# A change to a kernel

A Trainium2 kernel in Tile for eight cores. Each change is traced through the code before it is run; then its result is given, and at the end why.

## The inputs

From the reference program:

~~~python
kernel_name = 'mk_early_fusion_d1_tok_img1024_r4_0dfabd'
~~~

The reference program's inputs, by name, type and shape, before any split over the cores:

~~~text
x: bfloat16 [16, 3, 128, 128]
txt: bfloat16 [16, 77, 256]
L0_tok_ln1_g: bfloat16 [768]
L0_tok_ln1_b: bfloat16 [768]
L0_tok_W: bfloat16 [256, 768]
L0_tok_b: bfloat16 [256]
L0_tok_ln2_g: bfloat16 [256]
L0_tok_ln2_b: bfloat16 [256]
L0_attn_wq: bfloat16 [256, 256]
L0_attn_bq: bfloat16 [256]
L0_attn_wk: bfloat16 [256, 256]
L0_attn_bk: bfloat16 [256]
L0_attn_wv: bfloat16 [256, 256]
L0_attn_bv: bfloat16 [256]
L0_attn_wp: bfloat16 [256, 256]
L0_attn_bp: bfloat16 [256]
L0_ffn_W1: bfloat16 [8, 256, 512]
L0_ffn_b1: bfloat16 [8, 512]
L0_ffn_W3: bfloat16 [8, 256, 512]
L0_ffn_b3: bfloat16 [8, 512]
L0_ffn_W2: bfloat16 [8, 512, 256]
L0_ffn_b2: bfloat16 [8, 256]
L0_ffn_Wg: bfloat16 [256, 8]
L0_ffn_bg: bfloat16 [8]
L0_ffn_Wf: bfloat16 [256, 256]
L0_ffn_bf: bfloat16 [256]
~~~

## The kernel

This version passes the check below. Parts that the changes do not touch are left out, as marked.

~~~python
import concourse.bass as bass
from concourse import mybir
from concourse.libnrt import (
    PhysicalAddress,
    get_dma_mask_from_physical,
    logical_to_physical_core_id,
)
BF = mybir.dt.bfloat16
F32 = mybir.dt.float32
AF = mybir.ActivationFunctionType
ALU = mybir.AluOpType
AX = mybir.AxisListType
ET = mybir.EngineType
NEG = -1.0e30
NI, NT = 64, 77
T = NI + NT
N2 = 2 * T
CI = (NT, T)
CT = (0, T + NI)
IC = slice(NT, NT + 128)
def input_shard_spec():
    return {
        "x": (("core_a", "core_b", "hbm"), None, None, None),
        "txt": (("core_a", "core_b", "hbm"), None, None),
    }
def kernel(tc, ins, outs):
    nc = tc.nc
    out = outs[0]
    with (
        tc.sbuf_pool(name="cst", bufs=1) as cst,
        tc.sbuf_pool(name="wrk", bufs=3) as wrk,
        tc.tile_pool(name="drm", bufs=1, space=bass.MemoryType.DRAM) as drm,
        tc.tile_pool(name="psp", bufs=4, space=bass.MemoryType.PSUM) as psp,
        tc.tile_pool(name="psa", bufs=4, space=bass.MemoryType.PSUM) as psa,
    ):
        with tc.manual_schedule(engines={ET.PE, ET.Pool, ET.Activation, ET.DVE}):
            Kernel(tc, nc, ins, out, cst, wrk, {"h": psp, "at": psa}, drm).run()
def tcols(ap):
    a = ap[:, 0:NT].rearrange("p (b t) -> p b t", b=1)
    return bass.AP(a.tensor, a.offset, [list(a.ap[0]), [CT[1] - CT[0], 2], list(a.ap[2])])
class Kernel:
    def __init__(self, tc, nc, ins, out, cst, wrk, psp, drm):
        self.tc, self.nc, self.ins, self.out = tc, nc, ins, out
        self.cst, self.wrk, self.psp = cst, wrk, psp
        self.drm = drm
        self.uid = 0
        self.uh0 = None
        self.h1 = {}
        self.ttp, self.p1p = {}, {}
    def ct(self, name, shape, dt=BF):
        return self.cst.tile(shape, dt, name=name)
    def ps(self, tag, dt=F32):
        if dt == F32:
            return self.psp[tag].tile([128, 512], F32, name="ps" + tag, tag=tag)
        return self.psp[tag].tile([128, 1024], BF, name="pb" + tag, tag=tag)
    def rsqrt(self, dst, src, rows):
        nc = self.nc
        nc.scalar.activation(out=dst, in_=src, func=AF.Ln, bias=self.eps[0:rows])
        nc.scalar.activation(out=dst, in_=dst, func=AF.Exp, scale=-0.5)
    def ln_a(self, aps, rows):
        nc, n = self.nc, len(aps)
        self.uid += 1
        st = self.ct(f"st{self.uid}", [rows, n, 6], F32)
        mv = self.ct(f"mv{self.uid}", [rows, n, 2], F32)
        for i, ap in enumerate(aps):
            nc.vector.bn_stats(out=st[:, i, :], in_=ap)
        for i in range(n):
            nc.vector.bn_aggr(out=mv[:, i, :], in_=st[:, i, :])
        return mv
    def ln_b(self, mv, rows, n):
        self.uid += 1
        rs = self.ct(f"rs{self.uid}", [rows, n], F32)
        self.rsqrt(rs[:], mv[:, :, 1], rows)
        return rs
    def ln_b_pool(self, mv, rows, n):
        nc = self.nc
        self.uid += 1
        rs = self.ct(f"rs{self.uid}", [rows, n], F32)
        nc.gpsimd.tensor_scalar(out=rs[:], in0=mv[:, :, 1], scalar1=1e-5, scalar2=None, op0=ALU.add)
        nc.gpsimd.tensor_tensor(out=rs[:], in0=rs[:], in1=self.mhalf[0:rows, 0:n], op=ALU.pow)
        return rs
    def norm(self, dst, src, mv, rs, i):
        self.nc.vector.tensor_scalar(out=dst, in0=src, scalar1=mv[:, i, 0:1], scalar2=rs[:, i:i + 1],
                                     op0=ALU.subtract, op1=ALU.mult)
    def dummies(self, n, p=None, w=256):
        p = p or self.ps("at")
        for _ in range(n):
            self.nc.tensor.matmul(out=p[:, 0:w], lhsT=self.zt[:, 0:128], rhs=self.zt[:, 0:w], start=True, stop=True)
    def brow(self, name, src, n, eng):
        t = self.ct(name, [128, n])
        eng.dma_start(out=t[:], in_=src.rearrange("(o n) -> o n", o=1).broadcast_to([128, n]))
        return t
    def loads(self):
        nc, ins, ct = self.nc, self.ins, self.ct
# ... lines 95 to 100 left out
        XK = self.XK = ct("XK", [96, 16, 128])
# ... lines 102 to 128 left out
        def wload(nm):
            raw[nm] = ct(nm + "_raw", [128, 2, 256])
            nc.sync.dma_start(out=raw[nm][:], in_=ins["L0_attn_" + nm].rearrange("(c p) f -> p c f", p=128))
# ... lines 132 to 168 left out
    def pool_consts(self):
# ... lines 170 to 174 left out
        MT = self.MT = ct("MT", [128, 4, NT])
# ... lines 176 to 178 left out
        MI = self.MI = ct("MI", [128, 4, 64])
        TI = self.TI = ct("TI", [128, 4, 64])
# ... lines 181 to 190 left out
    def pool_consts2(self):
        nc, ct = self.nc, self.ct
        self.gT = ct("gT", [128, N2])
        nc.gpsimd.memset(self.gT[:], 0.0)
        self.recv_i = ct("recv_i", [128, 8, 256])
        self.recv_t = [ct(f"recv_t{b}", [NT, 8, 256]) for b in range(2)]
        self.Gt = ct("Gt", [NT, 2, 128])
        for t in [self.Gt, self.recv_i] + self.recv_t:
            nc.gpsimd.memset(t[:], 0.0)
    def front(self):
        nc, ct, ps, ident, e0, raw = self.nc, self.ct, self.ps, self.ident, self.e0, self.raw
        XK = self.XK
        gbp = ct("gbp", [2, 8, 2, 3, 16])
        gbv = self.gb[:].rearrange("p (y h f c) -> p h f c y", y=16, h=2, f=8)
        self.dummies(9, None, 512)
        gbc1 = ct("gbc1", [96, 8, 2])
        gcf = ct("gcf", [96, 8], F32)
# ... lines 208 to 215 left out
        WT = ct("WT", [96, 8, 256])
        pgb = ps("at", BF)
        txt_sb = self.txt_sb
        for q, (f0, f1) in enumerate(((0, 2), (2, 5), (5, 8))):
# ... lines 220 to 239 left out
        XG = ct("XG", [96, 8, 128])
# ... lines 241 to 247 left out
        mvt = self.ln_a([txt_sb[:, b, :] for b in range(2)], NT)
        pgm, psm = ps("at"), ps("at")
        self.dummies(2, pgm)
        pcs, pe, pcc = ps("h"), ps("h"), ps("h")
# ... lines 252 to 268 left out
        nmu = ct("nmu", [128, 1], F32)
        nc.vector.tensor_scalar(out=nmu[:], in0=psm[:, 0:1], scalar1=-1.0 / 768, scalar2=None, op0=ALU.mult)
        m2 = ct("m2", [128, 1], F32)
        nc.vector.tensor_tensor(out=m2[:], in0=nmu[:], in1=nmu[:], op=ALU.mult)
        va = ct("va", [128, 1], F32)
        nc.vector.tensor_scalar(out=va[:], in0=sq[:], scalar1=m2[:], scalar2=0.0, op0=ALU.subtract, op1=ALU.max)
        accs = ct("accs", [128, 256], F32)
        nc.scalar.copy(out=accs[:], in_=pcs[:, 0:256])
# ... lines 277 to 280 left out
        self.rsqrt(r1[:], va[:], 128)
        u0 = ct("u0", [128, 256], F32)
        nc.vector.scalar_tensor_tensor(out=u0[:], in0=accs[:], scalar=nmu[:], in1=pe[:, 0:256], op0=ALU.mult, op1=ALU.add)
        self.norm(xt_bf[:, 1], txt_sb[:, 1], mvt, rst, 1)
        pxt = ps("at", BF)
        for c in range(2):
            for b in range(2):
# ... lines 288 to 292 left out
        nc.scalar.copy(out=xTt[:].rearrange("p c b t -> p (c b) t"),
                       in_=pxt[:, 0:320].rearrange("p (x t) -> p x t", t=80)[:, :, 0:NT])
        nc.vector.scalar_tensor_tensor(out=y0[:], in0=u0[:], scalar=r1[:], in1=pcc[:, 0:256], op0=ALU.mult, op1=ALU.add)
        pbk = ps("at", BF)
        nc.tensor.transpose(out=pbk[:, 0:36], in_=self.bqk[:].rearrange("p i d -> p (i d)"), identity=ident[0:36, 0:36])
        bqkc = self.bqkc = ct("bqkc", [128, 36], F32)
        mv2 = self.ln_a([y0[:]], 128)
        nc.vector.tensor_copy(out=bqkc[:], in_=pbk[:, 0:36])
        QT = self.QT = ct("QT", [128, 4, N2])
        KT = self.KT = ct("KT", [128, 4, N2])
        self.qk = ((QT, self.wqp, 0), (KT, self.wkp, 32))
        pvt = ps("at")
        self.dummies(3, pvt)
        tps = []
        for gp in range(2):
# ... lines 308 to 318 left out
        def tev(k):
            dst, g, p, gi, c0 = tps[k]
            nc.scalar.activation(out=tcols(dst[:, g]),
                                 in_=p[:, gi * 154:(gi + 1) * 154].rearrange("p (b t) -> p b t", b=2),
                                 func=AF.Identity, bias=bqkc[:, c0 + g:c0 + g + 1])
# ... lines 324 to 342 left out
        self.m0n = ct("m0n", [NT, 2, 4, 4], F32)
        self.m1n = ct("m1n", [NT, 2, 4, 4], F32)
        self.tt_mm(0, 0, 3)
        self.tt_mm(0, 1, 2)
# ... lines 347 to 359 left out
        self.dummies(2, qp[0])
        for p, (dst, w, c0) in zip(qp, self.qk[::-1]):
            wv_ = w[:].rearrange("p c h d -> p c (h d)")
            for g in range(4):
# ... lines 364 to 367 left out
        self.mi_banks = self.masks(self.MI)
        nc.vector.tensor_tensor(out=QT[:, :, IC], in0=qp[1][:].rearrange("p (g t) -> p g t", g=4),
                                in1=bqkc[:, 0:4].rearrange("p (g o) -> p g o", o=1).broadcast_to([128, 4, 128]),
                                op=ALU.add)
        for g in range(4):
            nc.scalar.activation(out=KT[:, g, IC], in_=qp[0][:, g * 128:(g + 1) * 128], func=AF.Identity,
                                 bias=bqkc[:, 32 + g:33 + g])
        pv = ps("at")
        nc.tensor.matmul(out=pv[:, 0:256], lhsT=e0[:], rhs=self.bvr[:], start=True, stop=False)
        for c in range(2):
            nc.tensor.matmul(out=pv[:, 0:256], lhsT=xTi[:, c], rhs=raw["wv"][:, c], start=False, stop=(c == 1))
        nc.scalar.copy(out=self.Vi[:, :, 0:16], in_=pv[:, 0:256].rearrange("p (h d) -> p h d", d=16))
    def tt_mm(self, gp, i, nd):
        nc = self.nc
        p = self.ps("at")
        self.ttp[gp, i] = p
        self.dummies(nd, p)
        r = slice(32 * i, 32 * i + 32)
        nc.tensor.matmul(out=p[:, 0:308], lhsT=self.ident[:], rhs=self.MT[:].rearrange("p x t -> p (x t)"), start=True,
                         stop=False, skip_group_check=True)
        for j in range(2):
            for b in range(2):
                o = (j * 2 + b) * NT
                cols = slice(CT[b], CT[b] + NT)
                nc.tensor.matmul(out=p[0:NT, o:o + NT], lhsT=self.QT[r, gp * 2 + j, cols], rhs=self.KT[r, gp * 2 + j, cols],
                                 start=False, stop=(j == 1 and b == 1), skip_group_check=True, tile_position=(32 * i, 0))
    def tt_red(self, gp, i):
        p = self.ttp[gp, i]
        self.nc.vector.tensor_reduce(out=self.m0n[:, gp, i], in_=p[0:NT, 0:308].rearrange("p (x t) -> p x t", t=NT),
                                     axis=AX.X, op=ALU.max, negate=True)
    def masks(self, mask):
        banks = [self.ps("h" if i < 2 else "at") for i in range(4)]
        for i in range(4):
            self.nc.tensor.matmul(out=banks[i][:, 0:256], lhsT=self.ident[:], rhs=mask[:].rearrange("p g t -> p (g t)"),
                                  start=True, stop=False, skip_group_check=True)
        return banks
    def img_attention(self):
        nc, ct, ps, ident = self.nc, self.ct, self.ps, self.ident
        QT, KT = self.QT, self.KT
        def scores(banks, q, k):
            for g in range(4):
                for b in range(2):
                    kc = slice(b * 64, b * 64 + 64)
                    for i in range(4):
                        r = slice(32 * i, 32 * i + 32)
                        nc.tensor.matmul(out=banks[i][kc, g * 64:(g + 1) * 64], lhsT=q[0][r, g, q[1][b]],
                                         rhs=k[0][r, g, k[1][b]], start=False, stop=(g == 3 and b == 1),
                                         skip_group_check=True, tile_position=(32 * i, b * 64))
        full = [slice(CI[b], CI[b] + 64) for b in range(2)]
        loc = [slice(b * 64, b * 64 + 64) for b in range(2)]
        banks = self.mi_banks
        scores(banks, (QT, full), (KT, full))
        self.tt_mm(0, 2, 0)
        for i in range(4):
            nc.vector.tensor_reduce(out=self.NMi[:, :, i, 16], in_=banks[i][:, 0:256].rearrange("p (g t) -> p g t", g=4),
                                    axis=AX.X, op=ALU.max, negate=True)
        pq = [ps("h"), ps("h")]
        QI2 = ct("QI2", [128, 4, 128])
        for k in range(2):
            nc.tensor.matmul(out=pq[k][:, 0:256], lhsT=ident[:], rhs=QT[:, 2 * k:2 * k + 2, IC], start=True, stop=False,
                             skip_group_check=True)
        self.tt_red(0, 2)
# ... lines 430 to 436 left out
        nc.vector.tensor_copy(out=QI2[:, 2:4], in_=pq[1][:, 0:256].rearrange("p (g t) -> p g t", g=2))
        scores(banks, (KT, full), (QI2, loc))
        self.tt_mm(1, 0, 0)
        self.tt_red(0, 3)
# ... lines 441 to 445 left out
        PI = ct("PI", [128, 4, 4, 64])
# ... lines 447 to 450 left out
        for i in range(4):
            for g in range(4):
                h = g * 4 + i
                for b in range(2):
                    r = slice(b * 64, (b + 1) * 64)
                    nc.tensor.matmul(out=po[r, h * 17:(h + 1) * 17], lhsT=PI[r, i, g], rhs=self.Vi[r, h],
                                     start=(i == 0 and g == 0), stop=(i == 3 and g == 3), skip_group_check=True)
        hip = ps("h")
        hi = hip[:, 0:256]
        nc.tensor.matmul(out=hi, lhsT=ident[:], rhs=self.H0h[:], start=True, stop=False)
        nc.tensor.matmul(out=hi, lhsT=ident[:], rhs=self.H0l[:], start=False, stop=False)
        nc.tensor.matmul(out=hi, lhsT=self.e0[:], rhs=self.bpr[:], start=False, stop=False)
        self.p1_mm(0, (0, 1, 2, 3))
        Oi = ct("Oi", [128, 256])
        v = po[:, 0:272].rearrange("p (h d) -> p h d", d=17)
# ... lines 466 to 470 left out
        for c in range(2):
            nc.tensor.transpose(out=pt[:, c * 128:(c + 1) * 128], in_=Oi[:, c * 128:(c + 1) * 128], identity=ident[:])
        self.p1_red(0, 0)
        self.dummies(3, po)
        OTi = ct("OTi", [128, 2, 128])
        nc.vector.tensor_copy(out=OTi[:], in_=pt[:, 0:256].rearrange("p (c t) -> p c t", c=2))
        self.p1_red(0, 1)
        for c in range(2):
            nc.tensor.matmul(out=hi, lhsT=OTi[:, c], rhs=self.raw["wp"][:, c], start=False, stop=(c == 1))
# ... lines 480 to 482 left out
        rs = self.ln_b(mv, 128, 1)
        self.p1_red(0, 2)
        self.p1_red(0, 3)
        self.uh0 = ps("h")
        self.dummies(4, self.uh0)
# ... lines 488 to 494 left out
        for c in range(2):
            nc.tensor.transpose(out=pt[:, c * 128:(c + 1) * 128], in_=ni[:, c * 128:(c + 1) * 128], identity=ident[:])
        self.q2_pe0(0, "h")
        self.q2_pe(0)
        XTi = self.XTi = ct("XTi", [128, 2, 128])
        nc.vector.tensor_copy(out=XTi[:], in_=pt[:, 0:256].rearrange("p (c t) -> p c t", c=2))
        nc.scalar.copy(out=self.QT2[:, 0:4], in_=self.q2p[:, 0:308].rearrange("p (x t) -> p x t", t=NT))
        for i in range(1, 4):
            self.tt_red(1, i)
    def router_pe(self, tiles, rows, n, tag="at"):
        nc = self.nc
        pl = self.ps(tag)
        for t in range(n):
            o = pl[0:rows, t * 8:(t + 1) * 8]
            nc.tensor.matmul(out=o, lhsT=self.e0[:, 0:rows], rhs=self.bgr[:], start=(t == 0), stop=False,
                             skip_group_check=True)
            for c in range(2):
                nc.tensor.matmul(out=o, lhsT=tiles(t, c), rhs=self.Wg[:, c], start=False, stop=(c == 1),
                                 skip_group_check=True)
        return pl
    def router(self, name, pl, rows, n, tanh=False, mid=None):
        nc, ct = self.nc, self.ct
        L = pl[0:rows, 0:n * 8].rearrange("p (t e) -> p t e", e=8)
        M8 = ct("M8" + name, [rows, n, 8], F32)
        for t in range(n):
            nc.vector.max(out=M8[:, t], in_=L[:, t])
        D = ct("D" + name, [rows, n, 8], F32)
        nc.vector.tensor_tensor(out=D[:], in0=L, in1=M8[:, :, 0:1].broadcast_to([rows, n, 8]), op=ALU.subtract)
        E_ = ct("E" + name, [rows, n, 8], F32)
        if not tanh:
            nc.scalar.activation(out=E_[:], in_=D[:], func=AF.Exp)
        msk = ct("msk" + name, [rows, n, 8], F32)
        nc.vector.tensor_tensor(out=msk[:], in0=L, in1=M8[:, :, 1:2].broadcast_to([rows, n, 8]), op=ALU.is_ge)
        if tanh:
            th = ct("th" + name, [rows, n, 8], F32)
            nc.scalar.activation(out=th[:], in_=D[:], func=AF.Tanh, scale=0.5)
            if mid:
                mid()
            dn = ct("dn" + name, [rows, n, 8], F32)
            nc.vector.tensor_scalar(out=dn[:], in0=th[:], scalar1=-1.0, scalar2=1.0, op0=ALU.mult, op1=ALU.add)
            nc.vector.reciprocal(out=dn[:], in_=dn[:])
            nc.vector.scalar_tensor_tensor(out=E_[:], in0=th[:], scalar=1.0, in1=dn[:], op0=ALU.add, op1=ALU.mult)
        return E_, msk
    def gates(self, name, E_, msk, rows, n):
        nc, ct, ps = self.nc, self.ct, self.ps
        sm = ct("sm" + name, [rows, n, 1], F32)
        nc.vector.tensor_reduce(out=sm[:], in_=E_[:], axis=AX.X, op=ALU.add)
        Em = ct("Em" + name, [rows, n, 8], F32)
        nc.vector.tensor_tensor(out=Em[:], in0=E_[:], in1=msk[:], op=ALU.mult)
        rsm = ct("rsm" + name, [rows, n, 1], F32)
        nc.vector.reciprocal(out=rsm[:], in_=sm[:])
        G = self.Gt if name == "t" else ct("G" + name, [rows, n, 8])
        nc.vector.tensor_tensor(out=G[:, :, 0:8], in0=Em[:], in1=rsm[:].broadcast_to([rows, n, 8]), op=ALU.mult)
        self.G = G
    def gates2_pe(self, rows, n, tag="at"):
        nc, ps, G = self.nc, self.ps, self.G
        pg = self.pg = ps(tag, BF)
        for t in range(n):
            nc.tensor.transpose(out=pg[0:G.shape[2], t * 128:t * 128 + rows], in_=G[:, t], identity=self.ident[0:rows, 0:rows])
    def gates2_cp(self, rows, n, blocks, cp):
        nc, pg = self.nc, self.pg
        for t in range(n):
            cp(out=self.gT[0:8, blocks[t]:blocks[t] + rows], in_=pg[0:8, t * 128:t * 128 + rows])
    def l1(self, e, XT, n, ms, hh, mid=None, b1=False):
        nc = self.nc
        pp = [self.uh0 or self.ps("h")]
        self.uh0 = None
        for k, w in enumerate((self.W1, self.W3)):
            if k:
                if mid:
                    mid(pp[0])
                pp.append(self.ps("h"))
            if b1 and k == 0:
                r0 = e * 4 + ms[0]
                sel = self.ident[:, r0:r0 + len(ms)].rearrange("p (m o) -> p m o", o=1)
                nc.tensor.matmul(out=pp[0][:, 0:len(ms) * n].rearrange("p (m t) -> p m t", t=n), lhsT=self.b13r[:],
                                 rhs=sel.broadcast_to([128, len(ms), n]), start=True, stop=False, skip_group_check=True)
            for q, m in enumerate(ms):
                for c in range(2):
                    nc.tensor.matmul(out=pp[k][:, q * n:(q + 1) * n], lhsT=w[e][:, c, m * 128:(m + 1) * 128], rhs=XT[c],
                                     start=(c == 0 and not (b1 and k == 0)), stop=(c == 1), skip_group_check=True)
        return pp, e, n, ms, hh
    def l1ev(self, args):
        self.l1ev_act(args)
        self.l1ev_dve(args)
    def l1ev_act(self, args, part=None):
        nc = self.nc
        pp, e, n, ms, hh = args
        for q, m in enumerate(ms):
            if part and m not in part:
                continue
            a = self.h1[e, m, n] = self.wrk.tile([128, 160], BF, name="h1s", bufs=12)
            nc.scalar.activation(out=a[:, 0:n], in_=pp[0][:, q * n:(q + 1) * n], func=AF.Identity,
                                 bias=self.b13[:, 0, e, m:m + 1])
    def l1ev_act1(self, args):
        nc = self.nc
        pp, e, n, ms, hh = args
        w = len(ms)
        a = self.wrk.tile([128, 4, 160], BF, name="h1w", bufs=3)
        nc.scalar.copy(out=a[:, 0:w, 0:n], in_=pp[0][:, 0:w * n].rearrange("p (m t) -> p m t", t=n))
        for q, m in enumerate(ms):
            self.h1[e, m, n] = a[:, q]
    def l1ev_dve(self, args, part=None):
        nc = self.nc
        pp, e, n, ms, hh = args
        for q, m in enumerate(ms):
            if part and m not in part:
                continue
            a = self.h1.pop((e, m, n), None)
            if a is None:
                a = self.wrk.tile([128, 160], BF, name="h1s", bufs=12)
                nc.vector.tensor_scalar(out=a[:, 0:n], in0=pp[0][:, q * n:(q + 1) * n],
                                        scalar1=self.b13[:, 0, e, m:m + 1], scalar2=None, op0=ALU.add)
            nc.vector.scalar_tensor_tensor(out=hh[:, m, 0:n], in0=pp[1][:, q * n:(q + 1) * n],
                                           scalar=self.b13[:, 1, e, m:m + 1], in1=a[:, 0:n], op0=ALU.add, op1=ALU.mult)
    def silu(self, hh, n):
        s_ = self.wrk.tile([128, 4, 160], BF, name="hsil", bufs=5)
        self.nc.scalar.activation(out=s_[:, :, 0:n], in_=hh[:, :, 0:n], func=AF.Silu)
        return s_
    def gate(self, e, s_, n, gb, eng):
        hg = self.wrk.tile([128, 4, 160], BF, name="hg", bufs=6)
        eng.tensor_tensor(out=hg[:, :, 0:n], in0=s_[:, :, 0:n], in1=gb[:, e:e + 1].broadcast_to([128, 4, n]),
                          op=ALU.mult)
        return hg
    def l2(self, e, hg, n, mix):
        nc = self.nc
        for oc in range(2):
            for m in range(4):
                nc.tensor.matmul(out=mix[oc], lhsT=self.W2[e][:, m, oc * 128:(oc + 1) * 128],
                                 rhs=hg[:, m, 0:n], start=False, stop=(e == 7 and m == 3), skip_group_check=True)
    def l2_txt(self, e, hg, mix, bs):
        nc = self.nc
        for oc in range(2):
            for m in range(4):
                for b in bs:
                    nc.tensor.matmul(out=mix[b][:, oc * NT:(oc + 1) * NT], lhsT=self.W2[e][:, m, oc * 128:(oc + 1) * 128],
                                     rhs=hg[:, m, b * NT:(b + 1) * NT], start=False, stop=(e == 7 and m == 3),
                                     skip_group_check=True)
    def mix_init(self, mix, cols_list):
        nc = self.nc
        for oc in range(2):
            o0 = 0
            for k, cols in enumerate(cols_list):
                w = cols.stop - cols.start
                nc.tensor.matmul(out=mix[oc][:, o0:o0 + w], lhsT=self.be2[:, oc * 128:(oc + 1) * 128],
                                 rhs=self.gT[:, cols], start=(k == 0 and self.fresh(mix, oc)), stop=False,
                                 skip_group_check=True)
                o0 += w
    def fresh(self, mix, oc):
        return oc == 0 or mix[0].tensor is not mix[1].tensor
    def p1_mm(self, gp, ii, nd=0):
        nc = self.nc
        for i in ii:
            self.p1p[gp, i] = self.ps("at")
        self.dummies(nd, self.p1p[gp, ii[0]])
        for j in range(2):
            g = gp * 2 + j
            for b in range(2):
                for i in ii:
                    r = slice(32 * i, 32 * i + 32)
                    o = (j * 2 + b) * 64
                    nc.tensor.matmul(out=self.p1p[gp, i][0:NT, o:o + 64], lhsT=self.QT[r, g, CT[b]:CT[b] + NT],
                                     rhs=self.KT[r, g, CI[b]:CI[b] + 64], start=(j == 0 and b == 0),
                                     stop=(j == 1 and b == 1), skip_group_check=True, tile_position=(32 * i, 0))
    def p1_red(self, gp, i):
        self.nc.vector.tensor_reduce(out=self.m1n[:, gp, i],
                                     in_=self.p1p[gp, i][0:NT, 0:256].rearrange("p (x t) -> p x t", t=64), axis=AX.X,
                                     op=ALU.max, negate=True)
    def q2_mm(self, gp):
        nc = self.nc
        for b in range(2):
            nc.vector.tensor_tensor(
                out=self.NMt[:, b, gp * 2:gp * 2 + 2, :, 16].rearrange("p j i -> p i j"),
                in0=self.m0n[:, gp].rearrange("p i (j b) -> p i j b", b=2)[:, :, :, b],
                in1=self.m1n[:, gp].rearrange("p i (j b) -> p i j b", b=2)[:, :, :, b], op=ALU.min)
    def q2_pe0(self, gp, tag="at"):
        nc, ident = self.nc, self.ident
        p = self.q2p = self.ps(tag)
        for j in range(2):
            g = gp * 2 + j
            for b in range(2):
                o = (j * 2 + b) * NT
                nc.tensor.matmul(out=p[:, o:o + NT], lhsT=ident[:], rhs=self.QT[:, g, CT[b]:CT[b] + NT],
                                 start=(j == 0 and b == 0), stop=False, skip_group_check=True)
    def q2_pe(self, gp):
        nc, ident, p = self.nc, self.ident, self.q2p
        for j in range(2):
            g = gp * 2 + j
            for b in range(2):
                o = (j * 2 + b) * NT
                nc.tensor.matmul(out=p[:, o:o + NT], lhsT=self.NMt[:, b, g].rearrange("p i d -> p (i d)"),
                                 rhs=ident[0:NT, 0:NT], start=False, stop=(j == 1 and b == 1), skip_group_check=True)
    def q2_cp(self, gp):
        self.nc.vector.tensor_copy(out=self.QT2[:, gp * 4:gp * 4 + 4], in_=self.q2p[:, 0:308].rearrange("p (x t) -> p x t", t=NT))
    def p2(self, gp, ii, tags):
        nc = self.nc
        pj = {}
        for i, tag in zip(ii, tags):
            pj[i] = self.ps(tag)[:, 0:462].rearrange("p (j x) -> p j x", j=2)
        for j in range(2):
            g = gp * 2 + j
            for b in range(2):
                for i in ii:
                    r = slice(32 * i, 32 * i + 32)
                    nc.tensor.matmul(out=pj[i][b * 64:(b + 1) * 64, j, 0:NT], lhsT=self.KT[r, g, CI[b]:CI[b] + 64],
                                     rhs=self.QT2[r, g * 2 + b], start=True, stop=True, skip_group_check=True,
                                     tile_position=(32 * i, b * 64))
        for j in range(2):
            g = gp * 2 + j
            for b in range(2):
                for i in ii:
                    r = slice(32 * i, 32 * i + 32)
                    nc.tensor.matmul(out=pj[i][0:NT, j, (1 + b) * NT:(2 + b) * NT], lhsT=self.KT[r, g, CT[b]:CT[b] + NT],
                                     rhs=self.QT2[r, g * 2 + b], start=True, stop=True,
                                     skip_group_check=True, tile_position=(32 * i, 0))
        for i in ii:
            P = self.PT[:, gp, i]
            nc.scalar.activation(out=P[:, :, 0:NT], in_=pj[i][:, :, 0:NT], func=AF.Exp, scale=0.25)
            nc.scalar.activation(out=P[0:NT, :, NT:3 * NT], in_=pj[i][0:NT, :, NT:3 * NT], func=AF.Exp, scale=0.25)
            v = P[0:NT, :, NT:3 * NT].rearrange("p j (b t) -> p j b t", b=2)
            nc.gpsimd.affine_select(out=v, in_=v, pattern=[[0, 2], [0, 2], [1, NT]], compare_op=ALU.is_ge, fill=0.0, base=0,
                                    channel_multiplier=-1)
    def pv(self, gp):
        nc = self.nc
        po = self.po
        hs = [(g, i) for g in range(gp * 2, gp * 2 + 2) for i in range(4)]
        for g, i in hs:
            h = g * 4 + i
            for b in range(2):
                r = slice(b * 64, (b + 1) * 64)
                nc.tensor.matmul(out=po[b][:, h * 17:(h + 1) * 17], lhsT=self.PT[r, g // 2, i, g % 2, 0:128],
                                 rhs=self.Vi[r, h], start=(h == 0), stop=False, skip_group_check=True)
        for b in range(2):
            for g, i in hs:
                h = g * 4 + i
                nc.tensor.matmul(out=po[b][:, h * 17:(h + 1) * 17],
                                 lhsT=self.PT[0:NT, g // 2, i, g % 2, (1 + b) * NT:(1 + b) * NT + 128],
                                 rhs=self.Vt[:, b, h], start=False, stop=(h == 15), skip_group_check=True)
    def pv_norm(self):
        nc, po = self.nc, self.po
        self.Ot = self.ct("Ot", [NT, 2, 256])
        vs = [p[0:NT, 0:272].rearrange("p (h d) -> p h d", d=17) for p in po]
        rrs = [self.ct(f"rrt{b}", [NT, 16, 1], F32) for b in range(2)]
        for b in range(2):
            nc.vector.reciprocal(out=rrs[b][:], in_=vs[b][:, :, 16:17])
        for b in range(2):
            v, rr = vs[b], rrs[b]
            nc.vector.tensor_tensor(out=self.Ot[:, b].rearrange("p (h d) -> p h d", d=16), in0=v[:, :, 0:16],
                                    in1=rr[:].broadcast_to([NT, 16, 16]), op=ALU.mult)
    def t_transpose(self, src, name, eng):
        nc = self.nc
        pt = self.ps("at", BF)
        for c in range(2):
            for b in range(2):
# ... lines 749 to 753 left out
        i_ = pt[:, 0:320].rearrange("p (x t) -> p x t", t=80)[:, :, 0:NT]
        if eng == "act":
            nc.scalar.copy(out=o_, in_=i_)
        else:
            nc.vector.tensor_copy(out=o_, in_=i_)
        return dst
    def t_proj0(self):
        nc = self.nc
        p = self.htp = self.ps("at")
        nc.tensor.matmul(out=p[0:NT, :], lhsT=self.ident[0:NT, 0:NT], rhs=self.txt_sb[:].rearrange("p b d -> p (b d)"),
                         start=True, stop=False, skip_group_check=True)
        for b in range(2):
            nc.tensor.matmul(out=p[0:NT, b * 256:(b + 1) * 256], lhsT=self.e0[:, 0:NT], rhs=self.bpr[:], start=False,
                             stop=False, skip_group_check=True)
    def t_proj(self, OTt):
        nc = self.nc
        p = self.htp
        for b in range(2):
            o = p[0:NT, b * 256:(b + 1) * 256]
            for c in range(2):
                nc.tensor.matmul(out=o, lhsT=OTt[:, c, b], rhs=self.raw["wp"][:, c], start=False, stop=(c == 1),
                                 skip_group_check=True)
    def run(self):
        nc, tc, ct, ps = self.nc, self.tc, self.ct, self.ps
        self.loads()
        self.pool_consts()
        self.QT2 = ct("QT2", [128, 8, NT])
        self.PT = ct("PT", [128, 2, 4, 2, 2 * NT + 128])
        nc.gpsimd.memset(self.PT[64:128, :, :, :, NT:128], 0.0)
        nc.gpsimd.memset(self.PT[0:NT, :, :, :, 3 * NT:2 * NT + 128], 0.0)
        self.front()
        self.img_attention()
        self.pool_consts2()
        XTi = self.XTi
        xi = [XTi[:, c] for c in range(2)]
        hI = [ct(f"hI{e}", [128, 4, 128]) for e in range(8)]
        def l1i(e, mid=None, b1=False):
            return self.l1(e, xi, 128, range(4), hI[e], mid, b1)
        ev = self.l1ev
        act, dve = self.l1ev_act, self.l1ev_dve
        sI, hI_g, hT, hg, sT = {}, {}, {}, {}, {}
        gbi = ct("gbi", [128, 8, 128])
        gbt = ct("gbt", [128, 8, 154])
        def si(e):
            sI[e] = self.silu(hI[e], 128)
        def gi(e):
            hI_g[e] = self.gate(e, sI.pop(e), 128, gbi, nc.gpsimd)
        def l2i(e):
            self.l2(e, hI_g.pop(e), 128, mixi)
        def spread(dst, cols_list, name):
            n = sum(c.stop - c.start for c in cols_list)
            gd = self.drm.tile([8, n], BF, name=name)
            o = 0
            for c in cols_list:
                w = c.stop - c.start
                nc.sync.dma_start(out=gd[:, o:o + w], in_=self.gT[0:8, c])
                o += w
            nc.sync.dma_start(out=dst[:].rearrange("p e t -> p (e t)"),
                              in_=gd[:].rearrange("(o e) t -> o (e t)", o=1).broadcast_to([128, 8 * n]))
        rl = self.router_pe(lambda t, c: XTi[:, c], 128, 1, "h")
        al = (0, 1, 2, 3)
        u0 = l1i(0)
        self.p1_mm(1, al)
        E_, msk = self.router("i", rl, 128, 1)
        act(u0)
        for i in al:
            self.p1_red(1, i)
        self.q2_mm(1)
        def mid1(p_):
            self.p2(0, (0, 1), ("at", "at"))
            self.q2_pe0(1, "h")
        u1 = l1i(1, mid1, True)
        dve(u0)
        self.p2(0, (2, 3), ("at", "at"))
        self.q2_pe(1)
        self.q2_cp(1)
        self.gates("i", E_, msk, 128, 1)
        self.l1ev_act1(u1)
        def mid2(p_):
            self.gates2_pe(128, 1)
            self.gates2_cp(128, 1, [NT], nc.vector.tensor_copy)
            spread(gbi, [IC], "gdi")
            self.p2(1, al, ("at", "at", "h", "at"))
        u2 = l1i(2, mid2, True)
        dve(u1)
        self.t_proj0()
        self.po = [ps("at") for _ in range(2)]
        self.pv(0)
        u3 = l1i(3, lambda p_: self.pv(1))
        si(0)
        gi(0)
        self.l1ev_act1(u2)
        self.pv_norm()
        si(1)
        gi(1)
        dve(u2, (0, 1))
        OTt = self.t_transpose(self.Ot, "OTt", "dve")
        u4 = l1i(4, lambda p_: self.t_proj(OTt))
        dve(u2, (2, 3))
        act(u3)
        dve(u3, (0, 1))
        mv5 = self.ln_a([self.htp[0:NT, b * 256:(b + 1) * 256] for b in range(2)], NT)
        Ht = self.Ht = ct("Ht", [NT, 2, 256], F32)
        for b in range(2):
            nc.scalar.copy(out=Ht[:, b], in_=self.htp[0:NT, b * 256:(b + 1) * 256])
        rs5 = self.ln_b_pool(mv5, NT, 2)
        si(2)
        gi(2)
        dve(u3, (2, 3))
        act(u4)
        nt = ct("nt_bf", [NT, 2, 256])
        for b in range(2):
            self.norm(nt[:, b], Ht[:, b], mv5, rs5, b)
        dve(u4, (0, 1))
        mb = ps("at")
        mixi = [mb[:, 0:128], mb[:, 128:256]]
        self.mix_init(mixi, [IC])
        l2i(0)
        u5 = l1i(5)
        XTt = self.t_transpose(nt, "XTt", "dve")
        l2i(1)
        rl = self.router_pe(lambda t, c: XTt[:, c, t], NT, 2)
        xt = [XTt[:, c].rearrange("p b t -> p (b t)") for c in range(2)]
        def l1t(e, mid=None, aft=None, mid2=None):
            hh = hT[e] = self.wrk.tile([128, 4, 160], BF, name="hh")
            a0 = self.l1(e, xt, 154, (0, 1), hh)
            if mid:
                mid()
            act(a0)
            dve(a0)
            if aft:
                aft()
            if mid2:
                mid2()
            ev(self.l1(e, xt, 154, (2, 3), hh))
        def st(e):
            sT[e] = self.silu(hT.pop(e), 154)
        def gt(e):
            hg[e] = self.gate(e, sT.pop(e), 154, gbt, nc.gpsimd if e in (3, 4, 5) else nc.vector)
        def l2t(e):
            self.l2_txt(e, hg[e], mixt, (0, 1))
        act(u5)
        si(3)
        gi(3)
        dve(u4, (2, 3))
        Et, mskt = self.router("t", rl, NT, 2, tanh=True, mid=lambda: dve(u5))
        hh = hT[0] = self.wrk.tile([128, 4, 160], BF, name="hh")
        t0 = [self.l1(0, xt, 154, (0, 1), hh)]
        l2i(2)
        t0.append(self.l1(0, xt, 154, (2, 3), hh))
        act(t0[0])
        act(t0[1])
        self.gates("t", Et, mskt, NT, 2)
        si(4)
        gi(4)
        l2i(3)
        def mid6(p_):
            self.gates2_pe(NT, 2)
            self.gates2_cp(NT, 2, [CT[0], CT[1]], nc.scalar.copy)
            spread(gbt, [slice(CT[b], CT[b] + NT) for b in range(2)], "gdt")
            dve(t0[0])
            dve(t0[1])
        u6 = l1i(6, mid6)
        act(u6)
        dve(u6)
        hh = hT[1] = self.wrk.tile([128, 4, 160], BF, name="hh")
        t1 = self.l1(1, xt, 154, (0, 1), hh)
        ev(t1)
        si(5)
        gi(5)
        l2i(4)
        t1 = self.l1(1, xt, 154, (2, 3), hh)
        ev(t1)
        mt = [ps("at"), ps("at")]
        mixt = [p[:, 0:154] for p in mt]
        for b in range(2):
            for oc in range(2):
                nc.tensor.matmul(out=mixt[b][:, oc * NT:(oc + 1) * NT], lhsT=self.be2[:, oc * 128:(oc + 1) * 128],
                                 rhs=self.gT[:, CT[b]:CT[b] + NT], start=(oc == 0), stop=False, skip_group_check=True)
        u7 = l1i(7)
        st(0)
        act(u7)
        dve(u7)
        si(6)
        gi(6)
        l2i(5)
        l1t(2, None, lambda: gt(0))
        st(1)
        def mid3():
            gt(1)
            si(7)
            gi(7)
            st(2)
        l1t(3, lambda: l2t(0), mid3)
        l2i(6)
        l2t(1)
        gt(2)
        l1t(4)
        st(3)
        gt(3)
        l2t(2)
        l1t(5)
        st(4)
        gt(4)
        l2i(7)
        mTi = ct("mTi", [128, 2, 128])
        nc.vector.tensor_copy(out=mTi[:], in_=mb[:, 0:256].rearrange("p (c t) -> p c t", c=2))
        l1t(6)
        st(5)
        gt(5)
        hh = self.wrk.tile([128, 4, 160], BF, name="hh")
        l2t(3)
        v0 = self.l1(7, xt, 154, (0, 1), hh)
        oi = ct("oi", [128, 256])
        po = ps("at")
        nc.tensor.matmul(out=po[:, 0:256], lhsT=self.e0[:], rhs=self.bfr[:], start=True, stop=False)
        for c in range(2):
            nc.tensor.matmul(out=po[:, 0:256], lhsT=mTi[:, c], rhs=self.Wf[:, c], start=False, stop=(c == 1))
        v1 = self.l1(7, xt, 154, (2, 3), hh)
        nc.vector.tensor_tensor(out=oi[:], in0=po[:, 0:256], in1=self.Hi[:], op=ALU.add)
        self.recvs = [t[:] for t in [self.recv_i] + self.recv_t]
        with tc.collective(replica_groups=[list(range(8))], shared_outs=self.recvs, sems=3) as cc:
            self.gather(cc, 0, [(self.recv_i[:], oi[:])], True)
            ot = self.finish_txt(l2t, st, gt, mixt, gbt, hh, v0, v1, hg)
            self.gather(cc, 1, [(self.recv_t[b][:], ot[b][:]) for b in range(2)], False)
        self.stores(oi, ot)
    def finish_txt(self, l2t, st, gt, mixt, gbt, hh, v0, v1, hg):
        nc, ct, ps = self.nc, self.ct, self.ps
        act, dve = self.l1ev_act, self.l1ev_dve
        l2t(4)
        act(v0)
        st(6)
        act(v1)
        dve(v0)
        gt(6)
        dve(v1)
        l2t(5)
        po = [ps("h"), ps("h")]
        for b in range(2):
            nc.tensor.matmul(out=po[b][0:NT, 0:256], lhsT=self.e0[:, 0:NT], rhs=self.bfr[:], start=True,
                             stop=False, skip_group_check=True)
        s_ = self.wrk.tile([128, 4, 160], BF, name="hsil", bufs=5)
        h7 = self.wrk.tile([128, 4, 160], BF, name="hg", bufs=6)
        for m in (0, 2):
            nc.scalar.activation(out=s_[:, m:m + 2, 0:154], in_=hh[:, m:m + 2, 0:154], func=AF.Silu)
            nc.vector.tensor_tensor(out=h7[:, m:m + 2, 0:154], in0=s_[:, m:m + 2, 0:154],
                                    in1=gbt[:, 7:8].broadcast_to([128, 2, 154]), op=ALU.mult)
        mTt = ct("mTt", [128, 2, 2, NT])
        ot = [ct(f"ot{b}", [NT, 256]) for b in range(2)]
        for b in range(2):
            self.l2_txt(6, hg[6], mixt, (b,))
            for ms in ((0, 1), (2, 3)):
                for oc in range(2):
                    for m in ms:
                        nc.tensor.matmul(out=mixt[b][:, oc * NT:(oc + 1) * NT],
                                         lhsT=self.W2[7][:, m, oc * 128:(oc + 1) * 128],
                                         rhs=h7[:, m, b * NT:(b + 1) * NT], start=False, stop=(m == 3),
                                         skip_group_check=True)
            cp = nc.scalar.copy if b else nc.vector.tensor_copy
            cp(out=mTt[:, b], in_=mixt[b][:, 0:154].rearrange("p (c t) -> p c t", c=2))
        for b in range(2):
            for c in range(2):
                nc.tensor.matmul(out=po[b][0:NT, 0:256], lhsT=mTt[:, b, c], rhs=self.Wf[:, c], start=False,
                                 stop=(c == 1), skip_group_check=True)
            nc.vector.tensor_tensor(out=ot[b][:], in0=po[b][0:NT, 0:256], in1=self.Ht[:, b], op=ALU.add)
        return ot
    def gather(self, cc, k0, pairs, first):
        tc = self.tc
        for arm in tc.SwitchCoreId([ET.Pool]):
            rank = arm.logical % 8
            base = arm.logical - rank
            node = arm.node_id_4
            p0 = logical_to_physical_core_id(base, node, trn_type="TRN2")
            if rank == 0:
                if first:
                    cc.wait_entry_barrier(synchronizes=self.recvs)
                tot = 0
                for r in range(1, 8):
                    pr = logical_to_physical_core_id(base + r, node, trn_type="TRN2")
                    tot += bin(get_dma_mask_from_physical(pr, p0)).count("1")
                for k, (d, _) in enumerate(pairs):
                    cc.wait_inc(cc.sems[k0 + k], tot, acquire=[d])
            else:
                pa = PhysicalAddress.from_phys(p0)
                mask = get_dma_mask_from_physical(arm.pa.phys, p0)
                for k, (d, s) in enumerate(pairs):
                    cc.remote_dma(d[:, rank], s, remote_sem=cc.sems[k0 + k], pid=pa.pnc, routing_id=pa.rid,
                                  dma_engine_mask=mask)
    def stores(self, oi, ot):
        nc, out = self.nc, self.out
        ov = out.rearrange("(r b) t d -> t r b d", b=2)
        for b in range(2):
            nc.sync.dma_start(out=out[b, 0:64, :], in_=oi[b * 64:(b + 1) * 64, :])
        for b in range(2):
            nc.sync.dma_start(out=ov[0:64, 1:8, b], in_=self.recv_i[b * 64:(b + 1) * 64, 1:8])
        for b in range(2):
            eng = nc.scalar if b else nc.sync
            eng.dma_start(out=out[b, 64:T, :], in_=ot[b][:])
            eng.dma_start(out=ov[64:T, 1:8, b], in_=self.recv_t[b][:, 1:8])
~~~

## The check

Each version is built for the chip and then run in the instruction-level simulator with its race detector on. The run must end, and the outputs must be finite and agree with the reference within bounds. A version can fail by a data race, a semaphore race, a deadlock, NaN or inf, wrong values, a read of memory that it has not written, or a refusal by the build. The simulator fills memory that was never written with NaN and refuses most reads of bytes that still belong to an earlier tile. Tile gives a tile its slot at its first write; tiles of one tag take their slots in the order in which the code first writes them, while other ready work may be reordered; a deadlock over slots is found when the kernel is built.

## Change 1, to the kernel above

~~~diff
--- before.py
+++ after.py
@@ -555,7 +555,7 @@
         nc, pg = self.nc, self.pg
         for t in range(n):
             cp(out=self.gT[0:8, blocks[t]:blocks[t] + rows], in_=pg[0:8, t * 128:t * 128 + rows])
-    def l1(self, e, XT, n, ms, hh, mid=None, b1=False):
+    def l1(self, e, XT, n, ms, hh, mid=None, b1=False, mid0=None):
         nc = self.nc
         pp = [self.uh0 or self.ps("h")]
         self.uh0 = None
@@ -569,6 +569,8 @@
                 sel = self.ident[:, r0:r0 + len(ms)].rearrange("p (m o) -> p m o", o=1)
                 nc.tensor.matmul(out=pp[0][:, 0:len(ms) * n].rearrange("p (m t) -> p m t", t=n), lhsT=self.b13r[:],
                                  rhs=sel.broadcast_to([128, len(ms), n]), start=True, stop=False, skip_group_check=True)
+                if mid0:
+                    mid0()
             for q, m in enumerate(ms):
                 for c in range(2):
                     nc.tensor.matmul(out=pp[k][:, q * n:(q + 1) * n], lhsT=w[e][:, c, m * 128:(m + 1) * 128], rhs=XT[c],
@@ -656,6 +658,27 @@
                     nc.tensor.matmul(out=self.p1p[gp, i][0:NT, o:o + 64], lhsT=self.QT[r, g, CT[b]:CT[b] + NT],
                                      rhs=self.KT[r, g, CI[b]:CI[b] + 64], start=(j == 0 and b == 0),
                                      stop=(j == 1 and b == 1), skip_group_check=True, tile_position=(32 * i, 0))
+    def p1_pair(self, gp):
+        nc = self.nc
+        self.p1q = [self.ps("at") for _ in range(2)]
+        for k in range(2):
+            for j in range(2):
+                g = gp * 2 + j
+                for b in range(2):
+                    for c in range(2):
+                        i = 2 * k + c
+                        r = slice(32 * i, 32 * i + 32)
+                        o = (k * 4 + j * 2 + b) * 64
+                        nc.tensor.matmul(out=self.p1q[c][0:NT, o:o + 64], lhsT=self.QT[r, g, CT[b]:CT[b] + NT],
+                                         rhs=self.KT[r, g, CI[b]:CI[b] + 64], start=(k == 0 and j == 0 and b == 0),
+                                         stop=(k == 1 and j == 1 and b == 1), skip_group_check=True,
+                                         tile_position=(32 * i, 0))
+    def p1_pair_red(self, gp):
+        m = self.m1n[:, gp].rearrange("p (k c) x -> p c k x", c=2)
+        for c in range(2):
+            self.nc.vector.tensor_reduce(out=m[:, c],
+                                         in_=self.p1q[c][0:NT, :].rearrange("p (k x t) -> p k x t", k=2, t=64), axis=AX.X,
+                                         op=ALU.max, negate=True)
     def p1_red(self, gp, i):
         self.nc.vector.tensor_reduce(out=self.m1n[:, gp, i],
                                      in_=self.p1p[gp, i][0:NT, 0:256].rearrange("p (x t) -> p x t", t=64), axis=AX.X,
@@ -787,8 +810,8 @@
         XTi = self.XTi
         xi = [XTi[:, c] for c in range(2)]
         hI = [ct(f"hI{e}", [128, 4, 128]) for e in range(8)]
-        def l1i(e, mid=None, b1=False):
-            return self.l1(e, xi, 128, range(4), hI[e], mid, b1)
+        def l1i(e, mid=None, b1=False, mid0=None):
+            return self.l1(e, xi, 128, range(4), hI[e], mid, b1, mid0)
         ev = self.l1ev
         act, dve = self.l1ev_act, self.l1ev_dve
         sI, hI_g, hT, hg, sT = {}, {}, {}, {}, {}
@@ -812,29 +835,27 @@
                               in_=gd[:].rearrange("(o e) t -> o (e t)", o=1).broadcast_to([128, 8 * n]))
         rl = self.router_pe(lambda t, c: XTi[:, c], 128, 1, "h")
         al = (0, 1, 2, 3)
-        u0 = l1i(0)
-        self.p1_mm(1, al)
+        u0 = l1i(0, lambda p_: self.p2(0, (0, 1), ("at", "at")))
+        self.p1_pair(1)
         E_, msk = self.router("i", rl, 128, 1)
         act(u0)
-        for i in al:
-            self.p1_red(1, i)
+        self.p1_pair_red(1)
         self.q2_mm(1)
+        self.q2_pe0(1, "h")
+        self.p2(0, (2, 3), ("at", "at"))
         def mid1(p_):
-            self.p2(0, (0, 1), ("at", "at"))
-            self.q2_pe0(1, "h")
-        u1 = l1i(1, mid1, True)
-        dve(u0)
-        self.p2(0, (2, 3), ("at", "at"))
-        self.q2_pe(1)
-        self.q2_cp(1)
-        self.gates("i", E_, msk, 128, 1)
-        self.l1ev_act1(u1)
-        def mid2(p_):
+            self.l1ev_act1(([p_], 1, 128, range(4), hI[1]))
+            dve(u0, (0, 1))
+            self.q2_cp(1)
+            dve(u0, (2, 3))
+            self.gates("i", E_, msk, 128, 1)
+            self.p2(1, al, ("at",) * 4)
             self.gates2_pe(128, 1)
             self.gates2_cp(128, 1, [NT], nc.vector.tensor_copy)
             spread(gbi, [IC], "gdi")
-            self.p2(1, al, ("at", "at", "h", "at"))
-        u2 = l1i(2, mid2, True)
+        u1 = l1i(1, mid1, True, lambda: self.q2_pe(1))
+        u2 = l1i(2, None, True)
+        self.l1ev_act1(u2)
         dve(u1)
         self.t_proj0()
         self.po = [ps("at") for _ in range(2)]
@@ -842,7 +863,6 @@
         u3 = l1i(3, lambda p_: self.pv(1))
         si(0)
         gi(0)
-        self.l1ev_act1(u2)
         self.pv_norm()
         si(1)
         gi(1)
@@ -963,14 +983,18 @@
         gt(5)
         hh = self.wrk.tile([128, 4, 160], BF, name="hh")
         l2t(3)
-        v0 = self.l1(7, xt, 154, (0, 1), hh)
         oi = ct("oi", [128, 256])
         po = ps("at")
         nc.tensor.matmul(out=po[:, 0:256], lhsT=self.e0[:], rhs=self.bfr[:], start=True, stop=False)
         for c in range(2):
             nc.tensor.matmul(out=po[:, 0:256], lhsT=mTi[:, c], rhs=self.Wf[:, c], start=False, stop=(c == 1))
+        v0 = self.l1(7, xt, 154, (0, 1), hh)
         v1 = self.l1(7, xt, 154, (2, 3), hh)
         nc.vector.tensor_tensor(out=oi[:], in0=po[:, 0:256], in1=self.Hi[:], op=ALU.add)
+        st(6)
+        act(v0)
+        gt(6)
+        dve(v0)
         self.recvs = [t[:] for t in [self.recv_i] + self.recv_t]
         with tc.collective(replica_groups=[list(range(8))], shared_outs=self.recvs, sems=3) as cc:
             self.gather(cc, 0, [(self.recv_i[:], oi[:])], True)
@@ -981,11 +1005,7 @@
         nc, ct, ps = self.nc, self.ct, self.ps
         act, dve = self.l1ev_act, self.l1ev_dve
         l2t(4)
-        act(v0)
-        st(6)
         act(v1)
-        dve(v0)
-        gt(6)
         dve(v1)
         l2t(5)
         po = [ps("h"), ps("h")]
~~~

### Trace

1. Hunks in order.
- `l1` gains `mid0`, called inside `if b1 and k == 0:`, after the bias matmul into `pp[0]`.
- `p1_pair` puts four heads' scores into two "at" banks `p1q[0]` and `p1q[1]`; `p1_pair_red` reduces them into `m1n`.
- `l1i` passes `mid0` on.
- In `run`, `p2(0,(0,1))` moves into `l1i(0)`, `p1_pair(1)` replaces `p1_mm(1, al)`, and `q2_pe0`, `p2`, `q2_pe`, `q2_cp`, `gates` and the gate spread are re-ordered. `p2(1)` uses four "at" tiles, and `l1ev_act1(u2)` moves earlier.
- In the tail, `v0` moves behind `po`, and `st(6)`, `act(v0)`, `gt(6)`, `dve(v0)` move ahead of the collective.

2. Is `mid0` called once, and with its inputs ready? Only `u1` passes it, with `b1=True`. It runs `q2_pe(1)`, whose stationary operand is `NMt`, written by `q2_mm(1)` on DVE earlier. `q2_pe0(1, "h")` has opened `self.q2p` earlier on PE. `pp[0]` and `q2p` are separate live tiles, hence separate banks, so the two open groups do not clear each other's bits. Closed by `p = self.q2p = self.ps(tag)`.

3. `p1_pair` columns. First trip k=0, j=0, b=0: o=0; c=0 gives head 0, rows 0–31, bank A, and c=1 gives head 1, rows 32–63, bank B. Middle, k=1, j=0, b=0: o=4*64=256; c=0 gives head 2, rows 64–95, bank A. Last, k=1, j=1, b=1: o=7*64=448, ending at 512, exactly one bank. `start` is true only at k=0, j=0, b=0 for each bank; the other columns then have clear bits and are overwritten. Each column is written once, so the values are right.

4. `p1_pair_red`. `m1n[:, gp]` is [77,4,4]; "p (k c) x -> p c k x" sends index i=2k+c to (c,k). `m[:, c]` is [77,2,4], and the input [77,2,4,64] reduced over X has the same shape. The column order k, then j*2+b, matches `q2_mm`'s "(j b)". The layout holds.

5. Can two PE writes meet in one PSUM bank? At the turn from k=0 to k=1 the issue order is: head 0, `tile_position=(0, 0)`, bank A, columns 192–255; head 1, (32,0), bank B, columns 192–255; head 2, (64,0), bank A, columns 256–319; head 3, (96,0), bank B. Heads 0 and 2 are different row tiles of the same 32-row mode. Both write partitions 0–76, so quadrants 0–2 of bank A. Only one matmul, on another row tile, stands between them.

6. The Trainium skill's TensorE page says matmuls on different row groups run concurrently, with starts about 4 ns apart. Heads 0 and 2 can thus be in flight together, and so can heads 1 and 3 in bank B. Completion in program order does not keep them apart while they stream. The Trainium skill's PSUM page says different row tiles may not access one bank at the same time, that software must synchronise them, and that a measured overlap in one bank and quadrant raised the collision error.

7. Does anything order the pair? Both are PE instructions, and Tile gives two TensorE instructions queue order only, which does not suffice across row tiles. `p1_pair` contains no wait, and its k loop goes straight on. Disjoint columns do not help, as the hazard is per bank and quadrant. The removed `p1_mm` avoided this with `self.p1p[gp, i] = self.ps("at")`, one bank per row tile; `p2` and `scores` also use one bank per i. In `img_attention`'s `po`, the two row tiles write different quadrants. This is the finding; whether the detector flags so short an overlap is not settled by the lines.

8. "h" slots. After `img_attention`, `uh0` is live and `q2p` of group 0 is freed by the ACT copy. Then `rl`, `u0`'s second tile and `q2p` of group 1 make four with `uh0`. `u1`'s first tile needs a release: `router` on DVE frees `rl`, and `act(u0)` frees `uh0`, both ahead in their queues. `u1`'s second tile comes after `l1ev_act1`, `dve(u0)` and `q2_cp(1)`, which free three. No cycle.

9. "at" slots. The first `p2` takes two once `tt_red(1, i)` and the `XTi` copy have run on DVE; `p1_pair` takes two. `p2(0,(2,3))` needs two: the first pair's exponentials on ACT or `p1_pair_red` on DVE provide them, and both are queued earlier. `p2(1)` needs four, freed by those reductions and exponentials and by the exponentials of `p2(0,(2,3))`. `gates2_pe` then needs one `p2(1)` tile, freed by its ACT exponential. Afterwards `pg`, `htp` and two `po` fit in four.

10. Does `mid1` read before write? `l1ev_act1(([p_], 1, ...))` reads the finished W1 half and sets `h1[1, m, 128]`, which the later `dve(u1)` pops. `dve(u0, ...)` pops entries from `act(u0)` and reads `u0`'s second tile, finished in `l1i(0)`. `q2_cp(1)` fills `QT2[4:8]` before `p2(1)`; `QT2[0:4]` comes from the ACT copy ending `img_attention`. `gates` precedes `gates2_pe`. All are tracked dependencies.

11. `l1ev_act1(u2)` follows both halves of `u2` and only frees a bank sooner; `h1w` has three buffers for two tiles. `u4`'s second tile still waits for `act(u3)` or `dve(u2, (2, 3))`, whose DVE predecessors need only earlier PE work.

12. Tail. `st(6)` pops `hT[6]`, set by `l1t(6)`; `gt(6)` fills `hg[6]` before `l2_txt(6, ...)`. With `hg[4]` and `hg[5]` waiting, six "hg" buffers suffice. `act(v0)` and `dve(v0)` follow `v0`, and free its banks before `finish_txt` takes two "h" tiles. `v0` and `v1` take four "h" tiles after `l1t(6)`'s evacuations. `gt(6)` names no dropped value.

13. Left-out lines of `img_attention` hold some "at" allocations; nothing is concluded from them.

14. Ranking: arithmetic, shapes and slots close. One fault remains: at the k turn, two row tiles write one bank and the same quadrants with nothing ordering them. The forecast is a PSUM bank conflict reported as a race, with real doubt because a simulator that treats PE as strictly serial would let it pass.

Verdict before the run: it fails with a data race (chance of passing: 43 in 100).

### Result

The version failed with a data race.

~~~text
concourse.bass_interp.WorkerRaceCondition: Worker process crashed during simulation: 1 (exit code 1), 2 (exit code 1), 3 (exit code 1), 4 (exit code 1), 5 (exit code 1), 6 (exit code 1), 7 (exit code 1), 8 (exit code 1)
Worker 1 raised bass_rust.PsumBankConflict: PSUM bank conflict (core 0): PE WRITE(psat_859) and the earlier PE WRITE(psat_859) both use PSUM bank 4, partitions 0-31, and nothing orders them: the earlier instruction is PE instruction #738 and engine PE is only synchronized with PE instructions through #654. PSUM collision: two Tensor Engine matmuls from different row tiles (stationary operands at SBUF partitions 0 and 64, tiling mode 32x128) write the same PSUM bank quadrant (partitions 0-76 and 0-76) without ordering. The PE array runs different row tiles of one tiling mode concurrently; on tr [cut]
Prior Instruction I-867 :  PE Matmult out=[dt.float32@psat_859_set+192:[[512, 77], [1, 64]]] in=[dt.bfloat16@KT_422_set+987:[[1128, 32], [1, 64]], dt.bfloat16@QT_421_set+1051:[[1128, 32], [1, 77]]] start_tensor_calc=False stop_tensor_calc=False tile_size=(32, 128) tile_position=(0, 0) ldweights=False  layer=timed_kernel
Current Instruction I-869 :  PE Matmult out=[dt.float32@psat_859_set+256:[[512, 77], [1, 64]]] in=[dt.bfloat16@KT_422_set+72833:[[1128, 32], [1, 64]], dt.bfloat16@QT_421_set+72756:[[1128, 32], [1, 77]]] start_tensor_calc=False stop_tensor_calc=False tile_size=(32, 128) tile_position=(64, 0) ldweights=False  layer=timed_kernel
Prior Instruction Traceback:
File "kernel.py", line 37, in kernel
Kernel(tc, nc, ins, out, cst, wrk, {"h": psp, "at": psa}, drm).run()
File "kernel.py", line 839, in run
self.p1_pair(1)
File "kernel.py", line 672, in p1_pair
nc.tensor.matmul(out=self.p1q[c][0:NT, o:o + 64], lhsT=self.QT[r, g, CT[b]:CT[b] + NT],
~~~

## Trying a fix

Step 5 found it: PE #738, row tile 0, and I-869, row tile 64, meet in psat_859, bank 4, at columns 192 and 256. Each head needs its own bank, which `p1_mm` supplies; two calls of two heads keep the move of `p2(0, (0, 1))`.

~~~diff
--- before.py
+++ after.py
@@ -659,25 +659,4 @@
                                      rhs=self.KT[r, g, CI[b]:CI[b] + 64], start=(j == 0 and b == 0),
                                      stop=(j == 1 and b == 1), skip_group_check=True, tile_position=(32 * i, 0))
-    def p1_pair(self, gp):
-        nc = self.nc
-        self.p1q = [self.ps("at") for _ in range(2)]
-        for k in range(2):
-            for j in range(2):
-                g = gp * 2 + j
-                for b in range(2):
-                    for c in range(2):
-                        i = 2 * k + c
-                        r = slice(32 * i, 32 * i + 32)
-                        o = (k * 4 + j * 2 + b) * 64
-                        nc.tensor.matmul(out=self.p1q[c][0:NT, o:o + 64], lhsT=self.QT[r, g, CT[b]:CT[b] + NT],
-                                         rhs=self.KT[r, g, CI[b]:CI[b] + 64], start=(k == 0 and j == 0 and b == 0),
-                                         stop=(k == 1 and j == 1 and b == 1), skip_group_check=True,
-                                         tile_position=(32 * i, 0))
-    def p1_pair_red(self, gp):
-        m = self.m1n[:, gp].rearrange("p (k c) x -> p c k x", c=2)
-        for c in range(2):
-            self.nc.vector.tensor_reduce(out=m[:, c],
-                                         in_=self.p1q[c][0:NT, :].rearrange("p (k x t) -> p k x t", k=2, t=64), axis=AX.X,
-                                         op=ALU.max, negate=True)
     def p1_red(self, gp, i):
         self.nc.vector.tensor_reduce(out=self.m1n[:, gp, i],
@@ -837,8 +816,10 @@
         al = (0, 1, 2, 3)
         u0 = l1i(0, lambda p_: self.p2(0, (0, 1), ("at", "at")))
-        self.p1_pair(1)
+        self.p1_mm(1, (0, 1))
+        self.p1_mm(1, (2, 3))
         E_, msk = self.router("i", rl, 128, 1)
         act(u0)
-        self.p1_pair_red(1)
+        for i in al:
+            self.p1_red(1, i)
         self.q2_mm(1)
         self.q2_pe0(1, "h")
~~~

Each bank now receives one row tile until its reader frees it. The new risk is two more "at" tiles: heads 2 and 3 take the slots of `p2(0, (0, 1))`, whose exponentials stand earlier on ACT; `p2(0, (2, 3))` takes those freed by the first two reductions on DVE. The waits close no cycle. A second fault behind the first, in the reordered middle or the tail, remains possible, since the run stopped early. Chance of passing: 86 in 100.

The patched version passed the check.

The run confirms the cure: one row tile per bank, with no second fault in the check; the patched version was not run on a chip. It gives up the two-bank packing and the two wide reductions, so row positions 2 and 3 wait for freed "at" slots. The try's "Each head needs its own bank" is too strict: each bank of `p1_mm` holds two heads of one row position `i` (`j` = 0 and 1), and the need is one row position per bank, or an ordering between two. No run shows that splitting the call in two was needed. The forecast's account of which slots they take leans on left-out "at" allocations. No other printed place needs mending.

## Why change 1 failed

The deciding rule is on the Trainium skill's PSUM page: different row tiles may not access one bank at the same time, and software must order them. Queue order on PE does not suffice. Before the change, `self.p1p[gp, i] = self.ps("at")` in `p1_mm` gave each row position `i` its own bank.

A chip would be at risk too: the page measured error 1004 at 4 or more columns, and these writes have 64. This pair on a chip: not run.

The trace in hindsight. The forecast was right. Step 5 decided it, and steps 6 and 7 supplied the rule and the missing wait.

Step 1's "four heads' scores" is false: one `gp` covers two values of `g` and four of `i`, so eight heads; the "heads" 0 to 3 of steps 3, 5 and 6 are row positions `i`. Step 7's "The removed `p1_mm`" is false: only the call `self.p1_mm(1, al)` went, while the method and `self.p1_mm(0, (0, 1, 2, 3))` stay. Step 11's "need only earlier PE work" is false: `dve(u2, (0, 1))` also reads the tile that `l1ev_act1(u2)` writes on ACT; no cycle follows.

Step 9 rests partly on left-out "at" allocations in `img_attention`.

The first result settles the doubt of steps 7 and 14: the detector does not treat PE as serial across row tiles. Row positions 1 and 3 in the other bank: likely the same, not reported before the run stopped. The patched version passed, so in the code that the patch kept no second fault stood behind the first in this check.

To carry over. When a change packs several row-tiled matmuls into fewer PSUM tiles, list for each bank quadrant the row positions that write it, and look for a wait or an explicit drain wherever two of one tiling mode differ. Disjoint columns and PE issue order do not separate them.
